# A change to a kernel

A Trainium2 kernel in raw Bass for eight cores. Each change is traced through the code before it is run; then its result is given, and at the end why.

## The inputs

From the reference program:

~~~python
kernel_name = 'mk_macaron_d1_jaxref_2048_f2dcb5'
~~~

The reference program's inputs, by name, type and shape, before any split over the cores:

~~~text
L0_attn_x: float32 [16, 2048, 2048]
L0_attn_q_kernel: float32 [2048, 2048]
L0_attn_k_kernel: float32 [2048, 512]
L0_attn_v_kernel: float32 [2048, 512]
L0_attn_out_kernel: float32 [2048, 2048]
L0_ffn_in_gamma: float32 [2048]
L0_ffn_in_beta: float32 [2048]
L0_ffn_agg_w: float32 [2048, 2048]
L0_ffn_agg_b: float32 [2048]
L0_ffn_pn_gamma: float32 [2048]
L0_ffn_pn_beta: float32 [2048]
L0_ffn_d1_w: float32 [2048, 8192]
L0_ffn_d1_b: float32 [8192]
L0_ffn_d2_w: float32 [8192, 2048]
L0_ffn_d2_b: float32 [2048]
L0_ffn_bc_w: float32 [2048, 2048]
L0_ffn_bc_b: float32 [2048]
L0_ffn_gate_w: float32 [2048, 2048]
L0_ffn_gate_b: float32 [2048]
L0_ffn_out_gamma: float32 [2048]
L0_ffn_out_beta: float32 [2048]
~~~

## The kernel

This version passes the check below. Parts that the changes do not touch are left out, as marked.

~~~python
import math
from contextlib import ExitStack
import numpy as np
import concourse.bass as bass
import concourse.mybir as mybir
from concourse.bass_utils import run_bass_kernel_spmd
F32 = mybir.dt.float32
BF16 = mybir.dt.bfloat16
AF = mybir.ActivationFunctionType
ALU = mybir.AluOpType
AX = mybir.AxisListType.X
TWO_PI = 2.0 * math.pi
TWO_PI_A = 6.28125
TWO_PI_B = float(np.float32(TWO_PI - TWO_PI_A))
TWO_PI_C = float(np.float32(TWO_PI - TWO_PI_A - TWO_PI_B))
PI_LO = float(np.nextafter(np.float32(math.pi), np.float32(0)))
ROUND = 12582912.0
INV_FREQ = (np.float32(1.0) / np.power(np.float32(10000.0), np.arange(0, 128, 2, dtype=np.float32)
                                       / np.float32(128))).astype(np.float32)
S, T, D, HF, HD, NH, NKV, KSTEPS = 2, 2048, 2048, 8192, 128, 16, 4, 4
G = NH // NKV
KT = D // 128
TT = T // 128
NT = S * TT
KVW = NKV * HD
EXP_SHIFT = 16.0
NB = NT // 4
NU = NB * NH
NJ = NU * 8
# ... lines 30 to 36 stand in the diff
RING = (6, 4)
GATE_FROM = 12
GATE_LAST = 112
KEPT = range(18, 32)
PART = len(KEPT) // 2
def block(L):
    if L < 8:
        return "agg", 0, L
    if L >= NBLK - 8:
        return "bc", 0, L - (NBLK - 8)
    ks, i = divmod(L - 8, 64)
    return ("d1", ks, i) if i < 32 else ("d2", ks, i - 32)
def cast_block(f, L):
    return f == 0 and L >= NBLK - 8
def kept(f, L):
    stage, ks, i = block(L)
    return KEPT.index(i) if f == 0 and stage == "d2" and ks and i in KEPT else None
def chain_steps():
    idle = [("idle",)] * 2
    def norm(key, turn):
        yield ("stats", key)
        yield from idle
        yield ("mean", key)
        yield ("dev", key)
        yield ("norm", key)
        if turn is not None:
            yield from idle
            yield ("turn", turn)
            yield ("copy", turn)
            yield from idle
    yield from norm("x", None)
    yield from norm("in", 0)
    for L in range(NBLK):
# ... lines 70 to 107 left out
    out, before = {}, {}
# ... lines 109 to 144 left out
def thought_uses():
    for f in range(2):
        turned = "TA"[f]
        for step in STEPS[f]:
            if step[0] == "lout":
                yield ("acc", f, "last"), "A", "v"
            elif step[0] == "mean":
                yield ("ls", f, step[1]), "A", "v"
            elif step[0] == "turn":
                yield ("tr", f, step[1]), turned, "v"
            elif step[0] == "turnh":
                yield ("h", f, step[1], step[2]), turned, "v"
            elif step[0] == "block":
# ... lines 158 to 160 left out
                elif stage != "d1" and i == 0:
# ... lines 162 to 165 left out
    filled, emptied, before, last, n = {}, {}, {}, {}, {"v": 0, "a": 0}
# ... lines 167 to 170 left out
        before[key] = last.get(bank)
# ... lines 172 to 174 left out
def gate_chunks():
    out, q, total = [], 0, NT * 4
    for L in range(NBLK):
        if L < GATE_FROM:
            upto = 0
        elif L < FIRST:
# ... lines 181 to 206 left out
def acc_done(J):
    u, j = divmod(J, 8)
    return u * 8 + max(j, 1)
def build_nc():
# ... lines 211 to 218 left out
    for name, shape in [
        ("qk", [D, NH * HD]), ("kk", [D, KVW]), ("vk", [D, KVW]), ("ok", [NH * HD, D]),
# ... lines 221 to 233 left out
    vd = dint("vd", [S, NKV, 128, TT, HD], BF16)
    sgd = dint("sgd", [S, T, D], BF16)
    gwv, qkv_, kkv, vkv, okv = (w[k].rearrange("(a p) n -> p a n", p=128)
                                for k in ("gw", "qk", "kk", "vk", "ok"))
    def rows_of(t, n):
        return t[n // TT, (n % TT) * 128:(n % TT) * 128 + 128, :]
# ... lines 240 to 249 left out
    with ExitStack() as st:
# ... lines 251 to 289 left out
        wbig = sb("wbig", [128, KT, D], BF16)
# ... lines 291 to 327 left out
        with ExitStack() as sc:
# ... lines 329 to 331 left out
            cosT = sb2("cosT", [128, TT, 64])
            sinT = sb2("sinT", [128, TT, 64])
            wkv = sb2("wkv", [128, KT, 2 * KVW], BF16)
# ... lines 335 to 341 left out
            vq = sb2("vq", [128, NKV, 4, HD], BF16)
# ... lines 343 to 347 left out
            with ExitStack() as sc2:
                def sb2t(n, s, d=F32):
                    return sc2.enter_context(nc.sbuf_tensor(n, s, d))
                ang, rnd, red, pos = (sb2t(n, [128, TT, 64])[:, :, :] for n in ("ang", "rnd", "red", "pos"))
            qk = sb2("qkb", [128, 2, D + KVW], BF16)
# ... lines 353 to 355 left out
        with ExitStack() as sc:
# ... lines 357 to 361 left out
            with ExitStack() as sc2:
                kr = sc2.enter_context(nc.sbuf_tensor("kr", [128, 2, T], BF16))
                vr = sc2.enter_context(nc.sbuf_tensor("vr", [128, 2, TT, HD], BF16))
# ... lines 365 to 388 left out
        d_wb = sem("d_wb")
# ... lines 390 to 392 left out
        d_gw = [sem(f"d_gw{i}") for i in range(4)]
# ... lines 394 to 426 left out
        d_wkv = sem("d_wkv")
# ... lines 428 to 432 left out
        d_vs = sem("d_vs")
# ... lines 434 to 445 left out
        a_pj = sem("a_pj")
# ... lines 447 to 502 left out
        def home(f, L):
# ... lines 504 to 507 left out
            if i < 8:
                return wbig[:, 2 * i:2 * i + 2, :]
# ... lines 510 to 524 left out
        def to_block(chain):
            while True:
                step = next(chain)
                if step[0] == "block":
                    stage, ks, i = block(step[1])
                    if stage == "d1" and i % 8 == 7:
                        next(chain)
                    return
        def tile_at(n):
            s, qb = BLOCKS[n // 4]
            return s * TT + qb * 4 + TILES[n % 4]
# ... lines 536 to 543 left out
        def prog_sync():
# ... lines 545 to 555 left out
            def thought(f):
# ... lines 557 to 584 left out
                def load_last_kv(g):
                    s, kv = divmod(g, NKV)
# ... lines 587 to 589 left out
                    e.dma_start(t["win"][:, g % 3, 1, :], vd[s, kv].rearrange("p i d -> p (i d)")).then_inc(
# ... lines 591 to 594 left out
                else:
                    for s in range(S):
                        e.dma_start(t["win"][:, 3, s, :], qd[s * TT + TT - 1].rearrange(
# ... lines 598 to 600 left out
                for step in STEPS[f]:
# ... lines 602 to 604 left out
                    elif step[0] == "lred":
# ... lines 606 to 608 left out
                    elif step == ("copy", 0):
                        e.wait_ge(v_tn, f * 6 + 1)
                        load_norm(f, ("png", "pnb"))
                    elif step[0] == "block":
# ... lines 613 to 615 left out
                            store(step[1] + 2)
                        for L in LOADS_AT[f][step[1]]:
                            load(L)
                    yield step
            def store_sig(n):
                e.wait_ge(v_sg, n + 1)
                e.dma_start(rows_of(sgd, n), sg[:, n % 2, :]).then_inc(d_sg[n % 2], 16)
            def ffn1():
                e.wait_ge(g_zero, 2)
                load_last(0, x_in)
                load_norm(0, ("ing", "inb"))
                chain = thought(0)
                for L in range(NBLK):
                    to_block(chain)
                    for q in GATE[L]:
                        n, c = divmod(q, 4)
                        if c == 1 and n:
                            store_sig(n - 1)
                        if q == NT * 4 - 1:
                            store_sig(NT - 1)
                for i in range(2):
                    e.wait_ge(d_sg[i], 16 * (NT // 2))
            def proj():
                def load(n):
                    sl = n % 3
                    if n >= 3:
                        e.wait_ge(a_l1, n - 2)
                        e.wait_ge(d_x1[sl], 16 * (n // 3))
                    e.dma_start(x2t[:, sl, :], rows_of(x_in, n)).then_inc(d_xa[sl], 16)
                    if n >= 2:
                        e.wait_ge(v_x1, n - 1)
                    e.dma_start(sg2[:, n % 2, :], rows_of(sgd, n)).then_inc(d_sl[n % 2], 16)
# ... lines 648 to 653 stand in the diff
                    e.dma_start(qd[m], qT[:, :, :]).then_inc(d_qs, 16)
                    if m % 4 == 3:
# ... lines 656 to 670 stand in the diff
                        store_x1(n + 2)
                    if n:
                        store_qkv(n - 1)
                e.wait_ge(d_qs, 16 * NT)
                e.wait_ge(d_ks, 16 * (NT // 4))
                e.wait_ge(d_vs, 16 * (NT // 4))
                for i in range(3):
                    e.wait_ge(d_x1[i], 16 * len(range(i, NT, 3)))
            def attend():
                def load_group(g):
                    b, kv = divmod(g, NKV)
                    s, qb = BLOCKS[b]
                    n0 = s * TT + qb * 4
                    sl = g % 2
                    if g >= 2:
                        e.wait_ge(p_s, (g - 1) * 64)
                    e.dma_start(kr[:, sl, :], kd[s, kv]).then_inc(d_k[sl], 16)
                    e.dma_start(qr[:, sl, :, :, :].rearrange("d n h t -> d n (h t)"),
                                qd[n0:n0 + 4, :, kv * 4:kv * 4 + 4, :].rearrange(
                                    "n d h t -> d n (h t)")).then_inc(d_q[sl], 16)
                    if g >= 2:
                        e.wait_ge(p_pv, (g - 1) * 32)
                    e.dma_start(vr[:, sl, :, :], vd[s, kv]).then_inc(d_v[sl], 16)
                def load_x(n):
                    if n >= 2:
                        e.wait_ge(d_xo[n % 2], 16 * (n // 2))
                    e.dma_start(xa[:, n % 2, :], rows_of(xs1, tile_at(n))).then_inc(d_xr[n % 2], 16)
                def store_x(n):
                    e.wait_ge(v_op, 4 * n + 4)
                    e.dma_start(rows_of(xs2, tile_at(n)), xa[:, n % 2, :]).then_inc(d_xo[n % 2], 16)
                def load_piece(q):
                    c, t = divmod(q, 4)
                    if q == 8:
                        e.wait_ge(p_s, 2 * NJ)
                        e.wait_ge(p_pv, NJ)
                    elif q < 8 and q % 4 == 0:
                        e.wait_ge(d_xo[q // 4], 16 * ((NT - 4) // 2))
                    e.dma_start(piece(q), rows_of(xs1, tile_at(NT - 4 + t))[:, c * 512:(c + 1) * 512]).then_inc(
                        d_tr[c], 16)
                def store_piece(q):
                    c, t = divmod(q, 4)
# ... lines 712 to 724 stand in the diff
                        load_group(g + 1)
                    if i == 4 and g >= 5:
                        store_x(g - 5)
                        if g - 3 < NT - 4:
                            load_x(g - 3)
                    if J >= CHAIN_FROM:
                        next(chain, None)
                store_x(NT - 5)
                for q in range(16):
                    load_piece(q)
                for q in range(16):
                    store_piece(q)
                    for _ in range(8):
                        next(chain, None)
                for _ in chain:
                    pass
                e.wait_ge(d_to, 256)
            def ffn2_last():
                def load(n):
                    sl = n % 6
                    if n >= 6:
                        e.wait_ge(d_y[sl], 16 * (n // 6))
                    e.dma_start(x4[:, sl, :], rows_of(xs2, n)).then_inc(d_x4[sl], 16)
                def store(n):
                    e.wait_ge(v_y, n + 1)
                    e.dma_start(rows_of(y_out, n), x4[:, n % 6, :]).then_inc(d_y[n % 6], 16)
                for n in range(3):
                    load(n)
                for n in range(NT + 3):
                    if n >= 3:
                        store(n - 3)
                    if n + 3 < NT:
# ... lines 757 to 766 left out
        def prog_pool():
# ... lines 768 to 778 left out
            for i, c in enumerate((HD / D, 1.0 / KVW, HD * 1e-6, 1e-6)):
# ... lines 780 to 798 left out
            def thought(f):
                t = spaces[f]
                def load(L):
                    if not cast_block(f, L):
                        return
                    slot, ld, val = win_sem(f, L)
                    wait_slot(e, f, L)
                    e.dma_start(home(f, L), block_fp32(L)).then_inc(ld, 16)
                i = 0
                for step in STEPS[f]:
                    if step[0] == "dev":
                        i += 1
                        e.wait_ge(v_ve, f * 6 + i)
                        e.tensor_tensor(t["tq"][:, 2:3], t["tq"][:, 1:2], pw[:, 0:1],
                                        ALU.pow).then_inc(g_tr, 1)
                    elif step[0] == "block":
                        for L in LOADS_AT[f][step[1]]:
                            load(L)
                    yield step
            def load_out(g, b):
                e.dma_start(g[:, :], w["outg"][None, :].broadcast_to([128, D])).then_inc(d_out, 16)
                e.dma_start(b[:, :], w["outb"][None, :].broadcast_to([128, D])).then_inc(d_out, 16)
            def gate_ln(n):
                e.wait_ge(v_st, n + 1)
                if n:
                    e.wait_ge(g_ln, n)
                rsqrt(mv[:, n % 2, 1:2], mv[:, n % 2, 0:1], sA[:, n, 0:1], sA[:, n, 1:2], 1e-5, g_ln)
            def ffn1():
                zero_consts(0)
                chain = thought(0)
                e.dma_start(gbrow[:, :], w["gb"][None, :]).then_inc(d_gb, 16)
                load_out(gOB1, bOB1)
                for L in range(NBLK):
                    to_block(chain)
                    if L == 0:
                        for c in range(4):
                            e.dma_start(wbig[:, :, c * 512:(c + 1) * 512],
                                        gwv[:, :, c * 512:(c + 1) * 512]).then_inc(d_gw[c], 16)
                    if L == GATE_FROM:
                        gate_ln(0)
                        gate_ln(1)
                    for q in GATE[L]:
                        n, c = divmod(q, 4)
# ... lines 842 to 848 stand in the diff
                for j in range(64):
                    e.memset(freq[:, j:j + 1], float(INV_FREQ[j])).then_inc(g_tab, 1)
                e.iota(pos, pattern=[[128, TT], [0, 64]], base=0, channel_multiplier=1,
                       allow_small_or_imprecise_dtypes=True).then_inc(g_tab, 1)
                def copy_outer(i):
                    m, q = divmod(i, 4)
                    rows = slice(q * 512, (q + 1) * 512)
                    e.dma_start(outer[m, rows, :], w["bcw" if m else "aggw"][rows, :]).then_inc(d_outer, 16)
                def ln_out(n):
                    sl = n % 2
                    e.wait_ge(v_u2, n + 1)
                    if n:
                        e.wait_ge(g_l1, n)
                    if n >= 2:
                        e.wait_ge(a_v, n - 1)
                    rsqrt(mv2[:, sl, 1:2], mv2[:, sl, 0:1], lnr2[:, sl, 0:1], lnr2[:, sl, 1:2], 1e-6, g_l2)
                def ln_att(n):
                    sl = n % 2
                    e.wait_ge(v_s1, n + 1)
                    e.wait_ge(g_l2, n + 1)
                    if n >= 2:
                        e.wait_ge(a_l1, n - 1)
                    rsqrt(mv[:, sl, 1:2], mv[:, sl, 0:1], lnr[:, sl, 0:1], lnr[:, sl, 1:2], 1e-5, g_l1)
                ln_out(0)
                ln_att(0)
                ln_out(1)
                ln_att(1)
                ln_out(2)
                for n in range(NT):
                    sl = n % 2
                    if n + 2 < NT:
                        ln_att(n + 2)
# ... lines 881 to 917 left out
            e.dma_start(wbig[:, :, :], okv[:, :, :]).then_inc(d_wb, 16)
            chain = thought(1)
            for J in range(CHAIN_FROM, NJ):
                next(chain, None)
            for q in range(16):
                if q % 4 == 3:
                    c = q // 4
                    e.wait_ge(p_op, 4 * (NT - 4) + q + 1)
                    e.dma_start(wbig[:, :, c * 512:(c + 1) * 512],
                                gwv[:, :, c * 512:(c + 1) * 512]).then_inc(d_w4[c], 16)
                for _ in range(8):
                    next(chain, None)
            for _ in chain:
# ... lines 931 to 935 left out
        def prog_act():
# ... lines 937 to 940 left out
            def thought(f):
                t = spaces[f]
                if f == 0:
                    cast(0)
                    cast(1)
                for step in STEPS[f]:
                    if f == 0 and step[0] == "block" and step[1] + 2 < FIRST:
                        cast(step[1] + 2)
                    if step[0] == "lscore":
                        g = step[1]
                        e.wait_ge(p_lscore, g + 1)
                        e.activation(t["hb"][:, g * 64:g * 64 + 64], banks[f][0][:, (g % 2) * 64:(g % 2) * 64 + 64],
                                     AF.Exp, bias=-EXP_SHIFT, scale=1.0).then_inc(a_lexp, 1)
                    elif step[0] == "gelu":
                        _, ks, cb = step
                        e.wait_ge(p_u, PU["d1", f, ks, cb])
                        if (ks, cb) != (0, 0):
                            e.wait_ge(p_u, PU["h", f, ks - (cb == 0), (cb - 1) % 4])
                        e.activation(t["hb"][:, :], banks[f][0][:, :], AF.Gelu).then_inc(a_u, 1)
                    yield step
# ... lines 961 to 973 left out
            def ffn1():
                load_x(0)
                load_x(1)
                chain = thought(0)
                for L in range(NBLK):
                    to_block(chain)
                    if L == GATE_FROM:
                        normalise(0)
                    for q in GATE[L]:
                        n, c = divmod(q, 4)
                        if c == 0 and n + 1 < NT:
                            normalise(n + 1)
                        e.wait_ge(p_g, q + 1)
                        if c == 0 and n >= 2:
                            e.wait_ge(d_sg[n % 2], 16 * (n // 2))
                        e.activation(sg[:, n % 2, c * 512:(c + 1) * 512], pg[q % 4][:, :], AF.Tanh,
                                     scale=0.5).then_inc(a_th, 1)
            def proj():
                def out_norm(n):
                    sl = n % 2
                    e.wait_ge(g_l2, n + 1)
                    e.activation(sg2[:, sl, :], uu[:, :], AF.Identity, bias=lnr2[:, sl, 1:2],
                                 scale=lnr2[:, sl, 0:1]).then_inc(a_v, 1)
                def att_norm(n):
                    sl = n % 2
                    e.wait_ge(g_l1, n + 1)
                    if n:
                        e.wait_ge(p_trq, TRQ["x1", n - 1])
                    if n >= 2:
                        e.wait_ge(a_ss, 2 * n - 2)
                    e.activation(xn2[:, :], x2t[:, n % 3, :], AF.Identity, bias=lnr[:, sl, 1:2],
                                 scale=lnr[:, sl, 0:1]).then_inc(a_l1, 1)
# ... lines 1006 to 1012 stand in the diff
                    b = pt[(TRQ[key] - 1) % 4]
                    e.activation(dst, b[:, 0:width * 128].rearrange("p (a b) -> p a b", b=128),
                                 AF.Identity).then_inc(a_tr, 1)
                def empty_qk(m):
                    if m:
                        e.wait_ge(d_qs, 16 * m)
                    for h in range(2):
                        empty(("q%d" % h, m), qT[:, h * 8:h * 8 + 8, :], 8)
                    if m >= 4 and m % 4 == 0:
                        e.wait_ge(d_ks, 16 * (m // 4))
                    empty(("k", m), kq[:, :, (m % 4) * 128:(m % 4) * 128 + 128], 4)
                out_norm(0)
                att_norm(0)
                out_norm(1)
                out_norm(2)
                e.wait_ge(v_sin, 1)
                e.activation(sinT[:, :, :], red, AF.Sin).then_inc(a_tab, 1)
                e.wait_ge(v_cos, 1)
                e.activation(cosT[:, :, :], ang, AF.Sin).then_inc(a_tab, 1)
                e.wait_ge(a_tab, 2)
                for n in range(NT + 1):
                    sl = n % 2
                    if n < NT:
                        if n >= 2:
                            e.wait_ge(p_trq, TRQ["k", n - 2])
                        take(n, 0)
                        if n + 1 < NT:
                            att_norm(n + 1)
                        take(n, 1)
                        take(n, 2)
                        take(n, 3)
                        take(n, 4)
                        e.wait_ge(a_pj, n * 6 + 5)
                        if n >= 2:
                            e.wait_ge(g_rms, n - 1)
                        if n:
                            e.wait_ge(a_ss, 2 * n)
                        e.wait_ge(p_trq, TRQ["x1", min(n + 1, NT - 1)])
                        e.activation(xn2[:, :], qk[:, sl, 0:D], AF.Square,
                                     accum_out=ssq[:, sl, 0:1]).then_inc(a_ss, 1)
# ... lines 1053 to 1060 stand in the diff
                        c = n * 6 + 5
                        e.wait_ge(p_pj, c + 1)
                        if n >= 4 and n % 4 == 0:
# ... lines 1064 to 1069 stand in the diff
                    if u:
                        e.wait_ge(a_rc, u)
                        e.wait_ge(v_enc, u)
                    e.activation(rc[:, :], pM[u % 2][:, :], AF.Ln).then_inc(a_ls, 1)
                    e.wait_ge(a_ls, u + 1)
                    e.activation(rc[:, :], rc[:, :], AF.Exp, scale=-1.0).then_inc(a_rc, 1)
                chain = thought(1)
                for J in range(NJ):
                    for i in range(2):
                        kt = 2 * J + i
                        e.wait_ge(p_s, kt + 1)
                        if J >= 4 and i == 0:
                            e.wait_ge(p_pv, J - 3)
                            e.wait_ge(v_acc, acc_done(J - 4))
                        e.activation(pP[:, J % 4, i * 512:(i + 1) * 512], pS[kt % 3][:, :], AF.Exp,
                                     bias=-EXP_SHIFT, scale=1.0).then_inc(a_ex, 1)
                    if J % 8 == 5 and J >= 8:
                        invert(J // 8 - 1)
                    if J >= CHAIN_FROM:
                        next(chain, None)
                invert(NU - 1)
                for _ in chain:
                    pass
            def ffn2_last():
                def normalise(n):
                    e.wait_ge(g_ln4, n + 1)
                    if n >= 2:
                        e.wait_ge(p_x4, 2 * (n - 1))
                    e.activation(xn4[:, n % 2, :], x4[:, n % 6, :], AF.Identity, bias=sA[:, n, 1:2],
                                 scale=sA[:, n, 0:1]).then_inc(a_ln4, 1)
                def out_norm(n):
                    e.wait_ge(g_l4, n + 1)
                    e.activation(sg4[:, n % 4, :], u4[:, n % 2, :], AF.Identity, bias=lnr2[:, n % 2, 1:2],
# ... lines 1103 to 1124 left out
        def prog_dve():
# ... lines 1126 to 1147 left out
            def spread(f, dst):
                for i in range(8):
                    s, j = divmod(i, 4)
# ... lines 1151 to 1159 left out
            def thought(f):
# ... lines 1161 to 1179 left out
                for step in STEPS[f]:
# ... lines 1181 to 1183 left out
                    if kind == "lred":
                        seq(e.memset(t["tfm"][:, :, :, :], 0.0))
                        e.wait_ge(a_lexp, 2 * NKV)
                        e.tensor_reduce(ta[:, 0:32].rearrange("p (g h) -> p g h", h=4),
                                        t["hb"][:, :].rearrange("p (g i h) -> p g h i", i=TT, h=4), AX,
# ... lines 1189 to 1191 left out
                    elif kind == "lquot":
# ... lines 1193 to 1198 left out
                    elif kind == "ladd":
                        e.wait_ge(d_con, 160 * f + 96)
                        add_up(("acc", f, "last"))
                    elif kind == "stats":
                        if key == "x":
                            e.wait_ge(d_con, 160 * f + 96)
                        elif key != "in":
# ... lines 1206 to 1210 left out
                    elif kind == "dev":
# ... lines 1212 to 1217 left out
                    elif kind == "norm":
# ... lines 1219 to 1227 left out
                    elif kind == "copy":
# ... lines 1229 to 1231 left out
                    elif kind == "copyh":
# ... lines 1233 to 1236 left out
                    elif kind == "last":
                        add_up(("acc", f, KSTEPS - 1))
                        e.tensor_copy(t["tnb"][:, :], th).then_inc(v_tn, 1)
                    elif kind == "out":
# ... lines 1241 to 1248 left out
            def ffn1():
                build_sel(0)
                build_bsel(bsel1)
                chain = thought(0)
# ... lines 1253 to 1268 left out
                for L in range(NBLK):
                    to_block(chain)
# ... lines 1271 to 1274 left out
                    for q in GATE[L]:
                        n, c = divmod(q, 4)
# ... lines 1277 to 1286 left out
                for _ in chain:
                    pass
                spread(0, bcB1)
            def tables():
                e.wait_ge(g_tab, 65)
                fb = freq[:, :].unsqueeze(1).broadcast_to([128, TT, 64])
# ... lines 1293 to 1305 left out
            def proj():
                def mix(n):
                    sl = n % 2
                    e.wait_ge(d_sl[sl], 16 * (n // 2 + 1))
                    seq(e.tensor_tensor(sg2[:, sl, :], sg2[:, sl, :], bcB1[:, n // TT, :], ALU.mult))
# ... lines 1311 to 1336 left out
                def rope(n, i):
                    sl, it = n % 2, n % TT
                    src = qk[:, sl, 0:D] if i == 0 else qk[:, sl, D:D + KVW]
# ... lines 1340 to 1344 left out
                    e.tensor_scalar(cosR[:, i, 0:64], cosT[:, it, :], r, None, ALU.mult)
                    e.tensor_scalar(cosR[:, i, 64:128], cosT[:, it, :], r, None, ALU.mult)
                    e.tensor_scalar(sinR[:, i, 0:64], sinT[:, it, :], r, -1.0, ALU.mult, ALU.mult)
                    seq(e.tensor_scalar(sinR[:, i, 64:128], sinT[:, it, :], r, None, ALU.mult))
# ... lines 1349 to 1379 left out
            def attend():
                build_sel(1)
                chain = thought(1)
                def add_pair(J):
                    u, j = divmod(J, 8)
# ... lines 1385 to 1400 left out
                def normalise(u):
                    b, h = divmod(u, NH)
# ... lines 1403 to 1408 left out
                def project_out(i):
                    n, c = divmod(i, 4)
# ... lines 1411 to 1421 left out
                for u in range(NU + 1):
                    for j in range(8):
# ... lines 1424 to 1429 left out
                        if u < NU and u * 8 + j >= CHAIN_FROM:
                            next(chain, None)
                for i in range(NU - 16, NU):
                    project_out(i)
                    for _ in range(8):
                        next(chain, None)
                for _ in chain:
                    pass
            def ffn2_last():
# ... lines 1439 to 1450 left out
                def mix(n):
# ... lines 1452 to 1454 left out
                    seq(e.tensor_tensor(sg4[:, sl, :], sg4[:, sl, :], bcB4[:, n // TT, :], ALU.mult))
# ... lines 1456 to 1489 left out
        def prog_pe():
            e = nc.tensor
            def thought(f):
# ... lines 1493 to 1496 left out
                    wait_emptied(e, BEFORE[key])
                    for i in range(4):
                        q = e.transpose(turn_bank[:, i * 128:(i + 1) * 128], src[:, i * 128:(i + 1) * 128],
                                        ident[:, :])
                    q.then_inc(p_u, 1)
                e.wait_ge(v_sel, f + 1)
                for step in STEPS[f]:
                    kind, key = step[0], step[1] if len(step) > 1 else None
                    if kind == "lscore":
                        s, kv = divmod(key, NKV)
                        if key == 0:
                            e.wait_ge(d_lq, 32)
                        else:
                            e.wait_ge(a_lexp, key)
                        e.wait_ge(d_lkv[key % 3], 32 * (key // 3 + 1))
                        ql = t["win"][:, 3, s, :].rearrange("d (h t) -> d h t", t=128)
                        for i in range(TT):
                            c = (key % 2) * 64 + i * 4
                            q = e.matmul(acc_bank[:, c:c + 4], t["win"][:, key % 3, 0, i * 128:(i + 1) * 128],
                                         ql[:, kv * 4:kv * 4 + 4, 127], start=True, stop=True)
                        q.then_inc(p_lscore, 1)
                    elif kind == "lvalue":
                        e.wait_ge(a_lexp, key + 1)
                        for i in range(TT):
                            c = key * 64 + i * 4
                            q = e.matmul(acc_bank[:, 128 + key * 4:132 + key * 4],
                                         t["win"][:, key % 3, 1, i * 128:(i + 1) * 128], t["hb"][:, c:c + 4],
                                         start=(i == 0), stop=(i == TT - 1))
                        q.then_inc(p_lval, 1)
                    elif kind == "lsum":
                        e.wait_ge(v_last, 2)
                        e.matmul(acc_bank[:, 192:224], ones1[:, :], t["tnb"][:, 0:32], start=True,
# ... lines 1529 to 1535 stand in the diff
                                q = e.matmul(acc_bank[32 * j:32 * j + 32, :], enc[:, h, :],
                                             wbig[:, h, j * 512:(j + 1) * 512], start=(h == 0),
                                             stop=(h == NH - 1), tile_position=(0, 32 * j))
                        q.then_inc(p_u, 1)
                    elif kind == "mean":
                        ls += 1
                        e.wait_ge(v_ls, f * 6 + ls)
                        wait_emptied(e, BEFORE["ls", f, key])
                        e.matmul(acc_bank[:, 0:2], t["avg"][:, :], t["tmv"][:, :], start=True,
                                 stop=True).then_inc(p_u, 1)
                    elif kind == "turn":
                        tn += 1
                        e.wait_ge(v_tn, f * 6 + tn)
                        turn(("tr", f, key), t["tnb"])
                    elif kind == "turnh":
                        _, ks, cb = step
                        e.wait_ge(a_u, EMPTIED["d1", f, ks, cb][1])
                        turn(("h", f, ks, cb), t["hb"])
                    elif kind == "block":
                        L = step[1]
                        stage, ks, i = block(L)
                        per = {"d1": 8, "d2": 32, "agg": 8, "bc": 8}[stage]
                        use = (("d1", f, ks, i // 8) if stage == "d1" else
                               ("acc", f, ks if stage == "d2" else stage))
                        if i % per == 0:
                            wait_emptied(e, BEFORE[use])
                            if stage == "d2":
                                e.wait_ge(v_u, EMPTIED["h", f, ks, 3][1])
                            elif stage != "d1" or i == 0:
                                e.wait_ge(v_u, EMPTIED["tr", f, {"agg": 0, "d1": ks + 1, "bc": 5}[stage]][1])
                        if (f, L) in WIN:
                            slot, ld, val = win_sem(f, L)
                            e.wait_ge(ld, val)
                        elif ks == 1 and kept(f, L) is not None and kept(f, L) % PART == 0:
                            e.wait_ge(d_kept[kept(f, L) // PART], 16 * PART)
                        rows = home(f, L)
                        for a in range(2):
                            if f == 0 and L < FIRST:
                                e.wait_ge((v_cast, a_cast)[a], L + 1)
                            kt = (i % per) * 2 + a
                            if stage == "d2":
                                lhs = t["t2fm"][:, kt // 16, kt % 4, (kt // 4) % 4, :]
                            else:
                                lhs = t["tfm"][:, kt % 4, kt // 4, :]
                            for j in range(4):
                                q = e.matmul(acc_bank[32 * j:32 * j + 32, :], lhs,
                                             rows[:, a, j * 512:(j + 1) * 512],
                                             start=(kt == 0), stop=False, tile_position=(0, 32 * j))
# ... lines 1584 to 1594 left out
            def spread(f, bsel):
                e.wait_ge(v_bsel, f + 1)
                e.wait_ge(v_u, EMPTIED["acc", f, "bc"][1])
                for i in range(8):
                    s, j = divmod(i, 4)
                    wait_emptied(e, BEFORE["bb", f, i])
                    e.matmul(pA[:, :], bsel[:, j, s, :], bcv[:, :], start=True, stop=True).then_inc(p_u, 1)
            def gate(xfm, gbrow, n, c, p_done, a_emptied):
# ... lines 1603 to 1605 left out
                for kt in range(KT):
                    e.matmul(pg[q % 4][:, :], xfm[:, n % 2, kt, :], wbig[:, kt, c * 512:(c + 1) * 512],
                             start=(kt == 0), stop=False)
                e.matmul(pg[q % 4][:, :], ones1[0:1, :], gbrow[0:1, c * 512:(c + 1) * 512], start=False,
                         stop=True).then_inc(p_done, 1)
            def ffn1():
                chain = thought(0)
# ... lines 1613 to 1622 left out
                for L in range(NBLK):
                    to_block(chain)
# ... lines 1625 to 1627 left out
                    for q in GATE[L]:
                        n, c = divmod(q, 4)
                        if n == 0:
                            e.wait_ge(d_gw[c], 16)
                        if c == 0:
                            e.wait_ge(v_x, 2 * n + 2)
                        gate(xfm, gbrow, n, c, p_g, a_th)
                        if c == 1 and n + 1 < NT:
                            turn_x(n + 1)
                for _ in chain:
                    pass
                spread(0, bsel1)
            def proj():
                def turn(key, src, width):
                    i = TRQ[key] - 1
                    if i >= 4:
                        by, val = TURNED[TURNS[i - 4]]
                        e.wait_ge(v_tr if by == "v" else a_tr, val)
                    for j in range(width):
                        q = e.transpose(pt[i % 4][:, j * 128:(j + 1) * 128], src[:, j * 128:(j + 1) * 128],
                                        ident[:, :])
                    q.then_inc(p_trq, 1)
                def turn_x(n):
                    e.wait_ge(a_l1, n + 1)
                    for h in range(2):
                        turn(("x%d" % h, n), xn2[:, h * 1024:(h + 1) * 1024], 8)
                def turn_qk(n):
                    e.wait_ge(v_rope, n + 1)
                    for h in range(2):
                        turn(("q%d" % h, n), qk[:, n % 2, h * 1024:(h + 1) * 1024], 8)
                    turn(("k", n), qk[:, n % 2, D:D + KVW], 4)
                def chunk(n, i):
# ... lines 1660 to 1678 stand in the diff
                        chunk(n, i)
                    if n + 1 < NT:
# ... lines 1681 to 1689 stand in the diff
                    u, i = divmod(kt, TT)
                    g, h = divmod(u, 4)
                    sl = g % 2
                    if i == 0 and h == 0:
                        e.wait_ge(d_k[sl], 16 * (g // 2 + 1))
                        e.wait_ge(d_q[sl], 16 * (g // 2 + 1))
                    if kt >= 3:
                        e.wait_ge(a_ex, kt - 2)
                    e.matmul(pS[kt % 3][:, :], kr[:, sl, i * 128:(i + 1) * 128], qr[:, sl, :, h, :],
                             start=True, stop=True).then_inc(p_s, 1)
                def values(J):
                    u, j = divmod(J, 8)
                    g, h = divmod(u, 4)
                    sl = g % 2
                    if j == 0 and h == 0:
                        e.wait_ge(d_v[sl], 16 * (g // 2 + 1))
                    if j == 0 and u >= 2:
                        e.wait_ge(v_enc, u - 1)
                    e.wait_ge(a_ex, 2 * J + 2)
                    for i in range(2):
                        kt = 2 * j + i
                        q = e.matmul(pO[u % 2][:, :], vr[:, sl, kt, :], pP[:, J % 4, i * 512:(i + 1) * 512],
                                     start=(kt == 0), stop=(kt == TT - 1))
                    q.then_inc(p_pv, 1)
                def project_out(i, j):
                    b, r = divmod(i, 16)
                    c, t = divmod(r, 4) if b == NB - 1 else (r % 4, r // 4)
                    t = TILES[t]
# ... lines 1718 to 1724 stand in the diff
                        e.wait_ge(a_rc, min(i + 15, NU))
                    for kk in (2 * j, 2 * j + 1):
                        q = e.matmul(pM[i % 2][:, :], encT[:, b % 2, kk, t * 128:(t + 1) * 128],
                                     wbig[:, kk, c * 512:(c + 1) * 512], start=(kk == 0), stop=(kk == NH - 1))
                    if j == 7:
                        q.then_inc(p_op, 1)
                def key_sum(u):
                    e.wait_ge(v_acc, (u + 1) * 8)
                    if u >= 2:
                        e.wait_ge(a_rc, u - 1)
                    if u >= 16:
                        e.wait_ge(v_op, u - 15)
                    e.matmul(pM[u % 2][:, :], ones1[:, :], accb[:, u % 2, :], start=True,
                             stop=True).then_inc(p_sum, 1)
                chain = thought(1)
                for J in range(NJ):
                    u, j = divmod(J, 8)
                    scores(2 * J)
                    scores(2 * J + 1)
                    if J >= LAG:
                        values(J - LAG)
                    if j == 4 and u:
                        key_sum(u - 1)
                    if u >= NH:
                        project_out(u - NH, j)
                    if J >= CHAIN_FROM:
                        next(chain, None)
                for J in range(NJ - LAG, NJ):
                    values(J)
                key_sum(NU - 1)
                for i in range(NU - NH, NU):
                    for j in range(8):
                        project_out(i, j)
                        next(chain, None)
                for _ in chain:
# ... lines 1760 to 1819 left out
~~~

## The check

Each version is built for the chip and then run in the instruction-level simulator with its race detector on. The run must end, and the outputs must be finite and agree with the reference within bounds. A version can fail by a data race, a semaphore race, a deadlock, NaN or inf, wrong values, a read of memory that it has not written, or a refusal by the build. The simulator fills memory that was never written with NaN and refuses most reads of bytes that still belong to an earlier tile. The race detector takes semaphore waits and drains, with what follows from them, as order. Queue order serves between TensorE's matmuls and transposes, except in the row-tile case below; on another engine it does not order a compute instruction's write after an earlier compute instruction's read, whatever the distance. It also counts as data races, when nothing orders them, two engines on one PSUM bank and 32-partition quadrant, reads included; two matmuls from different row tiles of one tiling mode into one bank and quadrant; and two Pool instructions in which different Q7 cores both read or both write the same 16 partitions, the cores being counted from each operand's start partition. A wait on an engine's compute instruction covers its earlier compute instructions. Most reads of SBUF or PSUM bytes last written under another tensor's name are refused, padding included.

## Change 1, to the kernel above

~~~diff
--- before.py
+++ after.py
@@ -30,7 +30,7 @@
 LAG = 2
 BLOCKS = ((0, 3), (1, 3), (0, 0), (0, 1), (0, 2), (1, 0), (1, 1), (1, 2))
 TILES = (3, 0, 1, 2)
-CHAIN_FROM = 16
+CHAIN_FROM = 48
 NBLK = 8 + KSTEPS * 64 + 8
 FIRST = 72
 NW = (4, 4)
@@ -648,6 +648,12 @@
                 def store_x1(n):
                     e.wait_ge(v_x1, n + 1)
                     e.dma_start(rows_of(xs1, n), x2t[:, n % 3, :]).then_inc(d_x1[n % 3], 16)
+                def store_v(m):
+                    s, it = divmod(m, TT)
+                    if m % 4 == 3:
+                        e.wait_ge(a_pj, 6 * m + 6)
+                        e.dma_start(vd[s, :, :, it - 3:it + 1, :].rearrange("k p i d -> p k (i d)"),
+                                    vq[:, :, :, :].rearrange("p k i d -> p k (i d)")).then_inc(d_vs, 16)
                 def store_qkv(m):
                     s, it = divmod(m, TT)
                     e.wait_ge(a_tr, TURNED["q1", m][1])
@@ -656,15 +662,14 @@
                         e.wait_ge(a_tr, TURNED["k", m][1])
                         e.dma_start(kd[s, :, :, (it - 3) * 128:(it + 1) * 128].rearrange(
                             "k d t -> d k t"), kq[:, :, :]).then_inc(d_ks, 16)
-                        e.wait_ge(a_pj, 6 * m + 6)
-                        e.dma_start(vd[s, :, :, it - 3:it + 1, :].rearrange("k p i d -> p k (i d)"),
-                                    vq[:, :, :, :].rearrange("p k i d -> p k (i d)")).then_inc(d_vs, 16)
                 load(0)
                 load(1)
                 store_x1(0)
                 load(2)
                 store_x1(1)
                 for n in range(NT + 1):
+                    if n:
+                        store_v(n - 1)
                     if n + 3 < NT:
                         load(n + 3)
                     if n + 2 < NT:
@@ -712,13 +717,14 @@
                     e.wait_ge(v_op, 4 * (NT - 4) + q + 1)
                     e.dma_start(rows_of(xs2, tile_at(NT - 4 + t))[:, c * 512:(c + 1) * 512], piece(q)).then_inc(
                         d_to, 16)
+                load_group(0)
+                chain = thought(1)
+                next(chain)
                 e.wait_ge(g_zero, 4)
                 load_last(1, xs1)
                 load_norm(1, ("ing", "inb"))
-                load_group(0)
                 load_x(0)
                 load_x(1)
-                chain = thought(1)
                 for J in range(NJ):
                     g, i = divmod(J, 32)
                     if i == 0 and g + 1 < NB * NKV:
@@ -842,7 +848,9 @@
                         if c == 0 and n + 2 < NT:
                             gate_ln(n + 2)
                 e.wait_ge(p_win, 8 + 64 * (KSTEPS - 1) + 32 + KEPT[7] + 1)
-                e.dma_start(wbig[:, :, :], qkv_[:, :, :]).then_inc(d_wb, 16)
+                for c in range(4):
+                    e.dma_start(wbig[:, :, c * 512:(c + 1) * 512],
+                                qkv_[:, :, c * 512:(c + 1) * 512]).then_inc(d_gw[c], 16)
             def proj():
                 e.dma_start(wkv[:, :, 0:KVW], kkv[:, :, :]).then_inc(d_wkv, 16)
                 e.dma_start(wkv[:, :, KVW:2 * KVW], vkv[:, :, :]).then_inc(d_wkv, 16)
@@ -1006,7 +1014,7 @@
                 def take(n, i):
                     c = n * 6 + i
                     e.wait_ge(p_pj, c + 1)
-                    col = D if i == 0 else (i - 1) * 512
+                    col = i * 512
                     e.activation(qk[:, n % 2, col:col + 512], pj[c % 4][:, :], AF.Identity).then_inc(a_pj, 1)
                 def empty(key, dst, width):
                     e.wait_ge(p_trq, TRQ[key])
@@ -1053,8 +1061,6 @@
                         e.wait_ge(a_ss, 2 * n + 1)
                         e.activation(xn2[:, 0:KVW], qk[:, sl, D:D + KVW], AF.Square,
                                      accum_out=ssq[:, sl, 1:2]).then_inc(a_ss, 1)
-                    if n:
-                        empty_qk(n - 1)
                     if n + 3 < NT:
                         out_norm(n + 3)
                     if n < NT:
@@ -1064,6 +1070,8 @@
                             e.wait_ge(d_vs, 16 * (n // 4))
                         e.activation(vq[:, :, n % 4, :], pj[c % 4][:, :].rearrange("p (k d) -> p k d", d=HD),
                                      AF.Identity).then_inc(a_pj, 1)
+                    if n:
+                        empty_qk(n - 1)
             def attend():
                 def invert(u):
                     e.wait_ge(p_sum, u + 1)
@@ -1529,7 +1537,7 @@
                                  stop=True).then_inc(p_lval, 1)
                     elif kind == "lout":
                         e.wait_ge(v_last, 4)
-                        e.wait_ge(d_wb, 32)
+                        e.wait_ge(d_wb, 16)
                         enc = t["tfm"][:, :, :, :].rearrange("p a b c -> p (a b) c")
                         for h in range(NH):
                             for j in range(4):
@@ -1660,19 +1668,19 @@
                     c = n * 6 + i
                     if c >= 4:
                         e.wait_ge(a_pj, c - 3)
+                    if n == 0 and i < 4:
+                        e.wait_ge(d_gw[i], 32)
+                    elif n == 0 and i == 4:
+                        e.wait_ge(d_wkv, 32)
                     for kt in range(KT):
-                        if i == 0:
-                            wt = wkv[:, kt, 0:KVW]
-                        elif i == 5:
-                            wt = wkv[:, kt, KVW:2 * KVW]
+                        if i < 4:
+                            wt = wbig[:, kt, i * 512:(i + 1) * 512]
                         else:
-                            wt = wbig[:, kt, (i - 1) * 512:i * 512]
+                            wt = wkv[:, kt, (i - 4) * KVW:(i - 3) * KVW]
                         q = e.matmul(pj[c % 4][:, :], xf2[:, n % 2, kt, :], wt, start=(kt == 0),
                                      stop=(kt == KT - 1))
                     q.then_inc(p_pj, 1)
                 turn_x(0)
-                e.wait_ge(d_wkv, 32)
-                e.wait_ge(d_wb, 16)
                 for n in range(NT):
                     e.wait_ge(v_tr, TURNED["x1", n][1])
                     for i in range(3):
@@ -1681,9 +1689,9 @@
                         turn_x(n + 1)
                     chunk(n, 3)
                     chunk(n, 4)
+                    chunk(n, 5)
                     if n:
                         turn_qk(n - 1)
-                    chunk(n, 5)
                 turn_qk(NT - 1)
             def attend():
                 def scores(kt):
@@ -1718,7 +1726,7 @@
                     if r == 0:
                         e.wait_ge(v_enc, b * 16 + 2 * j + 2)
                     if j == 0 and i == 0:
-                        e.wait_ge(d_wb, 32)
+                        e.wait_ge(d_wb, 16)
                     if j == 0 and i >= 2:
                         e.wait_ge(v_op, i - 1)
                     if j == 0:
~~~

### Trace

1. Hunks in order.
- `CHAIN_FROM` goes from 16 to 48. It is read by sync, Pool, ACT, DVE and PE.
- `store_v` is split out of `store_qkv` and issued first in sync's trip n (`vq`, `vd`, `d_vs`, `a_pj`).
- In sync's `attend`, `load_group(0)`, `chain = thought(1)` and one `next(chain)` move above `e.wait_ge(g_zero, 4)`.
- The `qkv_` load into `wbig` becomes four column DMAs on `d_gw[c]`, so `d_wb` now counts only `okv`.
- `take` uses `col = i * 512`.
- ACT runs `empty_qk(n - 1)` after the V take.
- Both `d_wb` waits go from 32 to 16.
- PE `chunk` runs Q in i=0..3, K in 4 and V in 5. Its weight waits move into n == 0, and chunk 5 now precedes `turn_qk(n - 1)`.

2. Chunk and take columns. Does each PSUM bank still land in its place?
- PE chunk i<4 uses `wbig[:, kt, i*512:(i+1)*512]`; take i writes `qk` columns 0, 512, 1024 and 1536.
- i=4 uses `wkv[:, kt, 0:512]`, and take 4 writes column 2048 = D, the K region.
- i=5 uses `wkv[:, kt, 512:1024]`, which holds `vkv`; ACT's `c = n * 6 + 5` copies it to `vq`.
- Banks remain c % 4 behind `a_pj >= c-3`. The Q Square waits for `a_pj >= n*6+5`, which covers all five takes. Layout and counts agree.

3. `d_gw`. Can 32 be met by the wrong increments, or a wait for 16 meet the second DMA?
- Each `d_gw[c]` gets 16 from the gate load at L == 0 and 16 from the `qkv_` piece.
- PE waits for 16 at its first gate tile (from L=12). Pool issues the pieces after `p_win >= 8+192+32+25+1 = 258`, which PE raises far later.
- The first DMA has therefore landed and been waited for before the second is issued, and 32 needs both whole. The Trainium skill warns about two DMAs in flight sharing a semaphore; these are not in flight together.
- The same `p_win` wait protects the kept rows in `wbig`: KEPT[7]=25 at ks=3 is L=257. Gate reads end by L=112.

4. Weight waits in PE. For n=0, chunks 0..3 wait for `d_gw[i] >= 32`, and chunk 4 waits for `d_wkv >= 32`, both wkv DMAs. Chunk 5 follows on the same engine, and later tiles follow too. No weight read precedes its load.

5. `d_wb`. The only printed increment left is `okv`, giving 16. `lout` and `project_out` wait for 16. The guard before the `okv` DMA is left out. PE's last `wbig` read in proj is now count 190, where it was 191, so a bound valid for the old order still covers it. A `d_wb` wait in unseen lines cannot be checked.

6. Does the V order deadlock across ACT, sync and PE? Trip n=4:
- ACT takes 0..4, does the Squares, runs `out_norm(7)`, then waits for `d_vs >= 16` before V take 4.
- `store_v(3)` is first in sync's trip 4 and needs `a_pj >= 24`, which V take 3 gives in ACT trip 3.
- Sync reaches trip 4 after `store_qkv(2)`, which needs `empty_qk(2)` at the end of ACT trip 3. No circle there.
- Had the V store stayed behind `store_qkv(3)`, it would wait for `empty_qk(3)`, now behind V take 4. The hoist of `store_v(n - 1)` breaks that circle.
- `out_norm(7)` needs `load(7)`, issued in sync trip 4 after `store_v(3)`, and not behind `empty_qk(3)`.

7. PE against ACT over the `pt` banks. The printed issue order is x0(0), x1(0), x0(1), x1(1), x0(2), x1(2), q0(0), q1(0), k(0), x0(3), x1(3), q0(1).
- x1(3), in PE trip 2, needs the turn four before it, q0(0), emptied at the end of ACT trip 1. ACT trip 1's V take needs chunk (1,5), and its `empty_qk(0)` needs `turn_qk(0)`; PE issues both in trip 1.
- Chunk (1,5), c=11, needs `a_pj >= 8`, which is take (1,1) and is not behind the empties.
- ACT's Square in trip 2 waits for x1(3), which is now free. The order of turns and of empties is unchanged, so TRQ and TURNED hold.
- At trip NT, ACT runs only `empty_qk(31)`, after PE's `turn_qk(31)`. It ends.

8. Overwrites.
- `vq` slot 0 at n=4 is held by `d_vs >= 16`, and the store waits for `a_pj >= 6m+6`.
- `kq` slot 0 at m=4 waits for `d_ks >= 16`, from `store_qkv(3)` in sync trip 4; `empty_qk(4)` is in ACT trip 5.
- `qT` waits for `d_qs >= 16*m`, from `store_qkv(m-1)`, one trip earlier.
- `qk` slot reuse waits for `TRQ["k", n - 2]`, which stands behind rope and so behind the Squares.

9. Do the moves above `g_zero` read or write too early?
- `load_group(0)` reads `kd`, `qd` and `vd`, whose stores sync waited for at the end of `proj`: `d_qs >= 512`, `d_ks >= 128`, `d_vs >= 128`.
- Those waits also imply the last turns on PE, the last takes and empties on ACT, and the last rope on DVE, so bytes that `kr`, `vr` or `win` may inherit from proj are idle.
- The early `next(chain)` runs the prelude. Its printed part loads `win[:, 3, s, :]` from `qd`, and `load_last_kv` reads `vd`. These are whole tiles with no memset of them printed. `load_last`, `load_norm` and their `d_con` counts stay after `g_zero`.
- The first step's sync branch is partly left out.

10. Does sync one step ahead, with the chain from 48, hang?
- Sync at J does chain step J-47, while PE does that step at J+1. Sync issues `load_group(g+1)` at J=32g before its `next`, so PE at J+1 has its group.
- `load_x(g-3)` at J=32g+4 serves DVE's `project_out` i=4g-12, which PE's `project_out` starts at u=4g+4, J=32g+32. That is not delayed past need.
- Before the loop sync has one group loaded, enough for J up to 31. A wait on PE's chain in the first step would hang, but printed waits such as `v_tn` belong to later steps.
- The start at J=48 moves all engines alike. 976 calls of `next` in the loop, 128 in the tail and then a drain are the same on each.
- `lout` waits for `d_wb` itself, and the gate reload of `wbig` waits for late `p_op`.

11. Weighing. No printed line leaves a read, overwrite or wait open. The riskiest new access is V take n=4k into `vq` ahead of `empty_qk`; it is closed by `store_v(n - 1)` at the head of sync's trip, with `d_vs`. What remains is unseen: the first step of `thought(1)` on sync, and any hidden `d_wb` wait, either of which would show as a hang. The forecast is a pass.

Verdict before the run: it passes the check (chance of passing: 83 in 100).

### Result

The version passed the check. It also gave the right result on a Trainium2 chip.

## Why change 1 passed

A near version deadlocked:

~~~text
DeadlockException: Deadlock detected!
simulate(): machine quiescent with 5 timeline(s) still parked — deadlock:
  Core 0: ACT waits for SP, SP waits for ACT.
  Core 0: ACT is stuck at I-5307 (EventSemaphore, just before kernel.py:1066): d_vs (Sem178) is 0 and must be >= 16. SP I-1140 (DMACopy, kernel.py:660) would add 16, but comes 5 instructions after I-1135, where SP is stuck; 7 more instructions would add to it.
  Core 0: SP is stuck at I-1135 (EventSemaphore, just before kernel.py:654): a_tr (Sem195) is 9 and must be >= 11. ACT I-5311 (Activation, kernel.py:1017) would add 1, but comes 4 instructions after I-5307, where ACT is stuck; 86 more instructions would add to it.
[cut]
~~~

From that version to this one:

~~~diff
--- before.py
+++ after.py
@@ -649,4 +649,10 @@
                     e.wait_ge(v_x1, n + 1)
                     e.dma_start(rows_of(xs1, n), x2t[:, n % 3, :]).then_inc(d_x1[n % 3], 16)
+                def store_v(m):
+                    s, it = divmod(m, TT)
+                    if m % 4 == 3:
+                        e.wait_ge(a_pj, 6 * m + 6)
+                        e.dma_start(vd[s, :, :, it - 3:it + 1, :].rearrange("k p i d -> p k (i d)"),
+                                    vq[:, :, :, :].rearrange("p k i d -> p k (i d)")).then_inc(d_vs, 16)
                 def store_qkv(m):
                     s, it = divmod(m, TT)
@@ -657,7 +663,4 @@
                         e.dma_start(kd[s, :, :, (it - 3) * 128:(it + 1) * 128].rearrange(
                             "k d t -> d k t"), kq[:, :, :]).then_inc(d_ks, 16)
-                        e.wait_ge(a_pj, 6 * m + 6)
-                        e.dma_start(vd[s, :, :, it - 3:it + 1, :].rearrange("k p i d -> p k (i d)"),
-                                    vq[:, :, :, :].rearrange("p k i d -> p k (i d)")).then_inc(d_vs, 16)
                 load(0)
                 load(1)
@@ -666,4 +669,6 @@
                 store_x1(1)
                 for n in range(NT + 1):
+                    if n:
+                        store_v(n - 1)
                     if n + 3 < NT:
                         load(n + 3)
~~~

The easiest place to break is ACT's move of `empty_qk(n - 1)` behind the V take. In trip n=4 that take first waits for `e.wait_ge(d_vs, 16 * (n // 4))`, that is 16.

In the near version the V store stood at the end of `store_qkv(3)`. SP therefore first had to pass `e.wait_ge(a_tr, TURNED["q1", m][1])`. The message shows `a_tr` at 9 and 11 needed. Tiles 0 to 2 give three counts each, and tile 3's Q halves give the tenth and eleventh. Those come from `empty_qk(3)`, which ACT now runs after the V take. The message puts the `d_vs` increment, I-1140, five instructions behind stuck I-1135, and the next `a_tr` increment, I-5311, four behind stuck I-5307.

This version issues `store_v(n - 1)` at the head of sync's trip. It needs only `a_pj >= 24`, which V take 3 gave in ACT's previous trip, so `d_vs` reaches 16 without any empty of tile 3. In the kernel before the change, `empty_qk(n - 1)` stood before the V take, so the store's place in `store_qkv` was harmless.

The deciding rule comes from the code and the message: each queue runs in order, so an increment behind a blocked wait never arrives.

The trace in hindsight. The forecast was right. Step 6 decided it: it named the circle that a store left behind `store_qkv(3)` would make and the hoist that breaks it. The near run confirms this.

Step 10 is false at "128 in the tail and then a drain are the same on each": sync, Pool, PE and DVE call `next` 128 times there, but ACT does not, going from `invert(NU - 1)` straight to its drain. Sync also takes one step before the loop.

Step 3 rested on left-out lines for the gate's schedule and the increments of `p_win`, step 5 for the `okv` guard, step 7 for `TURNS`, step 9 for part of the first sync step. The pass settles the doubts about a hidden `d_wb` wait and that first step for this program.

To carry over. When a consumer's work is moved behind a wait for a store, list what the storing queue must pass before it issues that store. If one of those waits needs the moved work, the circle has to be broken, here by hoisting the store too.
